# A change to a kernel

A Trainium2 kernel in raw Bass. Each change is traced through the code before it is run; then its result is given, and at the end why.

## The kernel

This version passes the check below. Parts that the changes do not touch are left out, as marked.

~~~python
from contextlib import ExitStack
import numpy as np
import concourse.bass as bass
from concourse import mybir
F32 = mybir.dt.float32
F32R = mybir.dt.float32r
U32 = mybir.dt.uint32
I32 = mybir.dt.int32
ALU = mybir.AluOpType
ACT = mybir.ActivationFunctionType
AX = mybir.AxisListType
P = 128
NB = 8
NU = 2 * NB
TOK = 256
NT = TOK // P
D = 288
H = 16
# ... lines 19 to 34 stand in the diff
EPS1 = 1e-12
EXP_SET, GELU_SETS = "exp_and_others", ("gelu_and_others", "gelu_apprx_tanh_and_others")
M0, M1, S0, S1, V0, V1, W0, W1 = range(8)
PASSES = ((0, 0, P), (1, 1, P), (0, 3, P), (1, 4, P), (3, 0, P), (4, 1, P), (2, 2, KREM))
COL_BLOCKS = ((0, BLK), (BLK, 2 * BLK), (2 * BLK, 3 * BLK), (3 * BLK, 4 * BLK), (4 * BLK, QKW))
def wait(eng, sem, value):
    if value > 0:
        eng.wait_ge(sem, value)
def is_unit(u):
    return 0 <= u < NU
def layer_of(u):
    return u // NB
def n_half(u):
# ... lines 48 to 53 stand in the diff
VAR_BASE = [sum(VAR_STEPS[:q]) for q in range(len(NORMS))]
def build(nc, A, out):
    with ExitStack() as ctx:
        sb = lambda name, shape, dt=F32: ctx.enter_context(nc.sbuf_tensor(name, shape, dt))
        sem = lambda name: ctx.enter_context(nc.semaphore(name))
# ... lines 59 to 75 stand in the diff
        xp = sb("xp", [P, NT, D])
        xr = sb("xr", [P, 2, NT, D])
        bn = sb("bn", [P, 2, NT, 6])
        mv = sb("mv", [P, 2, NT, 2])
        vtmp = sb("vtmp", [P, 2, NT])
        vtmp2 = sb("vtmp2", [P, 2, NT])
        rstd = sb("rstd", [P, 2, NT])
        z = sb("z", [P, NT, ZW])
# ... lines 84 to 87 left out
        res = sb("res", [P, NT, D])
        stack = sb("stack", [P, 2, 2, H // 2 * TOK], F32R)
        qk_h = sb("qk_h", [P, 5 * TOK], F32R)
        qk_l = sb("qk_l", [P, 5 * TOK], F32R)
        qk_row = sb("qk_row", [P, NT, QKW])
        sq = sb("sq", [P, QKW])
        ss = sb("ss", [P, NT, 2 * H])
        rs = sb("rs", [P, NT, 2 * H])
        rt = sb("rt", [P, NT, 2 * H])
        mx = sb("mx", [P, NT * H])
        nm = sb("nm", [2 * H, TOK], F32R)
        prob = sb("prob", [P, RING, 2 * TOK])
        v_sb = sb("v_sb", [P, 2, NT * H, 32])
        o_sb = sb("o_sb", [P, 4, TOK])
        rcp = sb("rcp", [P, NT, H])
        o_row = sb("o_row", [P, NT, ZW])
        with ExitStack() as at:
            sw = lambda name, shape, dt=F32R: at.enter_context(nc.sbuf_tensor(name, shape, dt))
            wqkv = sw("wqkv", [P, 5, 3 * D])
            wproj = sw("wproj", [P, 5, D])
            w1 = sw("w1", [P, 5, F])
            w2 = sw("w2", [P, 2, NM, D])
            g_hi = sw("g_hi", [P, NM, TOK])
            g_lo = sw("g_lo", [P, NM, TOK])
            g_y = sw("g_y", [P, 2, 3, TOK], F32)
        with ExitStack() as at:
            sw = lambda name, shape: at.enter_context(nc.sbuf_tensor(name, shape, F32))
            wqkv_raw = sw("wqkv_raw", [P, 5, 3 * D])
            wproj_raw = sw("wproj_raw", [P, 5, D])
            w1_raw = sw("w1_raw", [P, 5, F])
            w2_raw = sw("w2_raw", [P, 2, NM, D])
# ... lines 119 to 130 stand in the diff
        ps = ctx.enter_context(nc.psum_tensor("ps", [P, 8, 512], F32))
# ... lines 132 to 142 stand in the diff
        wt_done, wr_done = sem("wt_done"), sem("wr_done")
        xp_in, xr_in = sem("xp_in"), [sem("xr_in0"), sem("xr_in1")]
        gate_a_in, gate_m_in = sem("gate_a_in"), sem("gate_m_in")
        stack_in, nm_in, v_in = ([sem(f"{s}{p}") for p in range(2)] for s in ("stack_in", "nm_in", "v_in"))
        v_out, stored = sem("v_out"), sem("stored")
        bn_done, aggr_done, var_done, rstd_done = (sem(s) for s in ("bn_done", "aggr_done", "var_done", "rstd_done"))
        z_done, zt_ps, y_done, hi_done, rem_done, lo_done = (
            sem(s) for s in ("z_done", "zt_ps", "y_done", "hi_done", "rem_done", "lo_done"))
        qk_ps, qkr_ps, qkh_done, qkl_done = (sem(s) for s in ("qk_ps", "qkr_ps", "qkh_done", "qkl_done"))
        row_done, sq_done, ss_done, rs_chain, norm_done, ht_ps = (
            sem(s) for s in ("row_done", "sq_done", "ss_done", "rs_chain", "norm_done", "ht_ps"))
        v_ps, v_done = sem("v_ps"), sem("v_done")
        ordq_done, ordk_done, wide_done = sem("ordq_done"), sem("ordk_done"), sem("wide_done")
        mx_ps, mx_done, nt_ps, nm_done = (sem(s) for s in ("mx_ps", "mx_done", "nt_ps", "nm_done"))
        sc_ps, exp_done, av_ps, osb_done = (sem(s) for s in ("sc_ps", "exp_done", "av_ps", "osb_done"))
        ot_ps, rcp_done, orow_done, or_ps, ohi_done, olo_done = (
            sem(s) for s in ("ot_ps", "rcp_done", "orow_done", "or_ps", "ohi_done", "olo_done"))
        pj_ps, gated_done, x_att = (sem(s) for s in ("pj_ps", "gated_done", "x_att"))
        f1_ps, gelu_done, ghi_done, glo_done = (sem(s) for s in ("f1_ps", "gelu_done", "ghi_done", "glo_done"))
        f2_ps, f2g_done, x_mlp = (sem(s) for s in ("f2_ps", "f2g_done", "x_mlp"))
        def q_of(u, phase):
            return NORM_AT[("attention", "mlp")[phase], u]
        def stacked(u):
            if layer_of(u) == 0:
                return stack_in[0], 16 * STACK_DMAS * (u + 1)
            return stack_in[u % 2], 16 * STACK_DMAS * ((u - NB) // 2 + 1 + (NB if u % 2 == 0 else 0))
        block = ctx.enter_context(nc.Block())
# ... lines 170 to 181 stand in the diff
            def load_xp(u):
                b = u % NB
                if u > 0:
                    sp.wait_ge(z_done, 4 * q_of(u - 1, 0) + 4)
                for half in range(NT):
                    if layer_of(u) == 0:
                        src = A["x"][b, P * half:P * half + P, :].rearrange("(j r) d -> r j d", r=H)
                    else:
                        sp.wait_ge(stored, 16 * (b + 1))
                        src = x_mid[b, P * half:P * half + P, :]
                    sp.dma_start(xp[:, half, :], src).then_inc(xp_in, 16)
            def load_xr(u):
# ... lines 194 to 196 left out
                src = A["x"] if layer_of(u) == 0 else x_mid
                sp.dma_start(xr[:, u % 2, :, :], src[b].rearrange("(t p) d -> p t d", p=P)).then_inc(xr_in[u % 2], 16)
# ... lines 199 to 204 left out
            def store_x(u):
                to = x_mid if layer_of(u) == 0 else out
                sp.wait_ge(x_mlp, 2 * u + 2)
                sp.dma_start(to[u % NB].rearrange("(t p) d -> p t d", p=P), xr[:, u % 2, :, :]).then_inc(stored, 16)
            def store_gates(layer):
                sp.wait_ge(rows_set, 2 * layer + 2)
                wait(sp, tanh_done, layer)
                sp.dma_start(gates_dram[layer].rearrange("b g d -> b (g d)"), ada_rows[layer]).then_inc(gates_out, 16)
            def stack_rows(u, side):
# ... lines 214 to 219 left out
                sp.wait_ge(qkh_done, 3 * u + 1 + side)
                for half in range(2):
                    for part, tile in enumerate((qk_h, qk_h, qk_l) if side == 0 else (qk_h, qk_l, qk_h)):
                        if tile is qk_l:
                            sp.wait_ge(qkl_done, 3 * u + 1 + side)
                        rows = slice(64 * half + DH * part, 64 * half + DH * part + DH)
                        cols = tile[0:BLK, 2 * TOK * side:2 * TOK * (side + 1)]
                        if layer_of(u) == 0:
                            to = stack[rows, par, side, 0:14 * P].rearrange("d (h a t) -> d h a t", h=7, a=2)
                            src = cols.rearrange("r (a f t) -> r a f t", a=2, f=2)[:, :, half, :]
                        else:
                            to = stack[rows, par, side, 0:7 * TOK].rearrange("d (h t) -> d h t", h=7)
                            src = cols[:, half * TOK:(half + 1) * TOK]
                        sp.dma_start(to.bitcast(F32), src.bitcast(F32)).then_inc(stacked(u)[0], 16)
            def stack_tail(u):
# ... lines 235 to 237 left out
                for side in range(2):
                    for half in range(2):
                        for part, tile in enumerate((qk_h, qk_h, qk_l) if side == 0 else (qk_h, qk_l, qk_h)):
                            rows = slice(64 * half + DH * part, 64 * half + DH * part + DH)
                            if layer_of(u) == 0:
                                to = stack[rows, par, side, 14 * P:16 * P].rearrange("d (h t) -> d h t", h=2)
                                src = tile[2 * DH * side:2 * DH * (side + 1), 4 * TOK + half * P:4 * TOK + (half + 1) * P]
                            else:
                                to = stack[rows, par, side, 7 * TOK:8 * TOK]
                                src = tile[2 * DH * side + half:2 * DH * (side + 1):2, 4 * TOK:5 * TOK]
                            sp.dma_start(to.bitcast(F32), src.bitcast(F32)).then_inc(stacked(u)[0], 16)
            def max_rows(u):
                par = u % 2
                sp.wait_ge(nm_done, u + 1)
                for half in range(2):
                    if layer_of(u) == 0:
                        row, src = stack[64 * half + KMAX:64 * half + KSUM, 1, 0, :], nm[H * half:H * half + H, 0:P]
                    else:
                        row, src = stack[64 * half + KMAX:64 * half + KSUM, par, 0, :], nm[8 * half:8 * half + 8, :]
                    sp.dma_start(row.bitcast(F32), src.bitcast(F32)).then_inc(nm_in[par], 16)
            def clear_pattern(u):
# ... lines 259 to 262 left out
                for half in range(2):
                    sp.dma_start(stack[64 * half + KDATA:64 * half + KMAX, u % 2, 1, :].rearrange("p (h t) -> p h t", t=P).bitcast(F32),
                                 apart_r[:, 2, :].unsqueeze(1).to_broadcast([8, H, P]).bitcast(F32)).then_inc(zero_in, 16)
            def v_to_groups(u):
# ... lines 267 to 269 left out
                for half in range(2):
                    sp.dma_start(v_dram[par].rearrange("(j f r) d -> f r j d", f=2, r=H)[half], v_row[:, half, :]).then_inc(v_out, 16)
                sp.wait_ge(v_out, 32 * u + 32)
                wait(sp, av_ps, 4 * (u - 1))
# ... lines 274 to 288 stand in the diff
                    sp.dma_start(stack[64 * half + KDATA:64 * half + KMAX, 0, side, :].rearrange("p (h t) -> p h t", t=P).bitcast(F32),
                                 apart_r[:, side, :].unsqueeze(1).to_broadcast([8, H, P]).bitcast(F32)).then_inc(fill_in, 16)
                sp.dma_start(stack[64 * half + KMAX:64 * half + KSUM, 0, 1, :].rearrange("p (h t) -> p h t", t=P).bitcast(F32),
                             ones_r[0:1, :].unsqueeze(1).to_broadcast([1, H, P]).bitcast(F32)).then_inc(fill_in, 16)
            def step(n):
# ... lines 294 to 296 left out
                if is_unit(X) and layer_of(X) == 1:
                    if X - NB < 2:
                        clear_pattern(X)
                    stack_rows(X, 0)
                    stack_rows(X, 1)
# ... lines 302 to 312 stand in the diff
                    sp.wait_ge(f2_ps, 2 * NB)
                    load_w2(1)
                if is_unit(O):
                    load_gate_m(O)
# ... lines 317 to 322 left out
                if is_unit(S):
                    load_xr(S)
                if is_unit(R) and layer_of(R) == 0:
# ... lines 326 to 341 stand in the diff
                    store_gates(1)
                    sp.wait_ge(gates_out, 32)
            for n in range(-2, NU + 2):
# ... lines 345 to 347 left out
        def _(pool):
            def norm_scale(u, phase):
                q = q_of(u, phase)
                k = phase
                pool.wait_ge(aggr_done, 2 * q + 2)
                if layer_of(u) == 0:
                    pool.tensor_tensor(vtmp[:, k, :], mv[:, k, :, 1], floor[:, :], ALU.add).then_inc(var_done, 1)
                    pool.wait_ge(var_done, VAR_BASE[q] + 1)
                else:
                    pool.tensor_tensor(vtmp2[:, k, :], mv[:, k, :, 0], mv[:, k, :, 0], ALU.mult).then_inc(var_done, 1)
                    pool.wait_ge(var_done, VAR_BASE[q] + 1)
                    pool.tensor_tensor(vtmp2[:, k, :], vtmp2[:, k, :], mv[:, k, :, 1], ALU.add).then_inc(var_done, 1)
# ... lines 360 to 363 left out
            def h_lo(u, phase):
# ... lines 365 to 368 left out
            def add_attention(u, t):
# ... lines 370 to 372 left out
                pool.tensor_tensor(xr[:, u % 2, t, :], xr[:, u % 2, t, :], res[:, t, :], ALU.add).then_inc(x_att, 1)
            def add_mlp(u, t):
                pool.wait_ge(f2g_done, 2 * u + t + 1)
                pool.tensor_tensor(xr[:, u % 2, t, :], xr[:, u % 2, t, :], res[:, t, :], ALU.add).then_inc(x_mlp, 1)
# ... lines 377 to 380 left out
            def qk_norm(u, t):
# ... lines 382 to 384 left out
                scale = rs[:, t, 0:28].rearrange("p (b h) -> p b h", b=4)
                pool.tensor_tensor(main, main, scale.unsqueeze(2).to_broadcast([P, 4, DH, 7]), ALU.mult)
                rest = qk_row[:, t, 4 * BLK:QKW].rearrange("p (s d i) -> p s d i", s=2, d=DH)
                scale = rs[:, t, 28:32].rearrange("p (s i) -> p s i", s=2)
                pool.tensor_tensor(rest, rest, scale.unsqueeze(2).to_broadcast([P, 2, DH, 2]), ALU.mult).then_inc(norm_done, 1)
            def blocks_low(raw, w, layer, hi, lo):
                for blk in range(2):
                    pool.wait_ge(hi, 2 * layer + blk + 1)
# ... lines 393 to 398 left out
            def step(n):
# ... lines 400 to 431 left out
                if n == -2:
                    blocks_low(wproj_raw, wproj, 0, wp_hi, wp_lo)
                if n == -1:
                    blocks_low(w1_raw, w1, 0, w1_hi, w1_lo)
# ... lines 436 to 439 left out
            pool.memset(neg_half[:, :], -0.5).then_inc(pool_set, 1)
            pool.wait_ge(pool_set, 1)
            pool.memset(stack[:, 0, :, :].rearrange("p a t -> p (a t)").bitcast(F32), 0.0)
            pool.memset(v_sb[:, :, :, DH + 1:32].rearrange("p a t e -> p (a t) e"), 0.0)
            pool.memset(v_sb[:, :, :, DH:DH + 1].rearrange("p a t e -> p (a t) e"), 1.0).then_inc(set_up, 1)
            blocks_low(wqkv_raw, wqkv, 0, wq_hi, wq_lo)
            for n in range(-2, NU + 2):
# ... lines 447 to 454 stand in the diff
                    end = min(c + QKW, width)
                    wait(act, wr_done, tmp)
                    act.activation(sq[0:KREM, 0:end - c].bitcast(F32R), raw[0:KREM, 2, c:end], ACT.Copy).then_inc(wt_done, 1)
                    tmp += 1
            def w2_high(layer):
                act.wait_ge(w2_in, 48 * (layer + 1))
                for c in range(3):
                    m = slice(3 * c, 3 * c + 3)
                    act.activation(w2[:, 0, m, :], w2_raw[:, 1, m, :], ACT.Copy).then_inc(w2_hi, 1)
            def modulate(u, phase):
                q = q_of(u, phase)
                wait(act, rem_done, q)
                wait(act, lo_done, q)
                act.wait_ge(mod_set, (1 if phase == 0 else 2) if layer_of(u) == 0 else 3)
                for blk in range(3):
                    rows = P if blk < 2 else 3 * REM
                    act.wait_ge(zt_ps, 2 * q + (1 if blk < 2 else 2))
                    src = ps[0:rows, M0, blk * TOK:(blk + 1) * TOK] if blk < 2 else ps[0:rows, M1, 0:TOK]
                    b = u % NB
                    act.activation(y[0:rows, blk, :], src, ACT.Identity, bias=mod[0:rows, layer_of(u), 2 * phase, blk, b:b + 1],
                                   scale=mod[0:rows, layer_of(u), 2 * phase + 1, blk, b:b + 1]).then_inc(y_done, 1)
            def qk_high(u, part):
# ... lines 477 to 482 left out
                rows, cols = (BLK, 2 * TOK) if part < 2 else (4 * DH, TOK)
                bank = (S0, S1, S0)[part] if layer_of(u) == 0 else W1
                act.activation(qk_h[0:rows, 2 * TOK * part:2 * TOK * part + cols], ps[0:rows, bank, 0:cols], ACT.Copy,
                               scale=qk_gain[0:rows, layer_of(u), part:part + 1]).then_inc(qkh_done, 1)
# ... lines 487 to 500 left out
            def values_out(u, t):
# ... lines 502 to 505 left out
                else:
                    wait(act, av_ps, 4 * (u - 1))
                    act.activation(v_sb[:, u % 2, t * H:(t + 1) * H, 0:DH],
                                   ps[:, (V0, V1)[t], 0:D].rearrange("p (h d) -> p h d", h=H), ACT.Copy).then_inc(v_done, 1)
# ... lines 510 to 541 left out
            def negate_max(u):
                act.wait_ge(nt_ps, u + 1)
                wait(act, nm_in[(u - 1) % 2], 32 * ((u - 1) // 2 + 1) if u > 0 else 0)
                rows, cols = (2 * H, P) if layer_of(u) == 0 else (H, TOK)
                act.activation(nm[0:rows, 0:cols], ps[0:rows, M0, 0:cols], ACT.Copy, scale=-1.0).then_inc(nm_done, 1)
# ... lines 547 to 555 left out
            def step(n):
# ... lines 557 to 587 left out
                if is_unit(S):
                    o_copy(S, 1)
                chunk(6)
# ... lines 591 to 603 stand in the diff
                if is_unit(S):
                    o_copy(S, 2)
                if is_unit(X) and layer_of(X) == 0:
# ... lines 607 to 629 left out
                if is_unit(O):
                    g_high(O, 2)
                if G == 7:
# ... lines 633 to 648 stand in the diff
        def _(dve):
            def blocks_rest(raw, w, tmp, width):
                for c in range(0, width, QKW):
                    end = min(c + QKW, width)
                    tmp += 1
                    dve.wait_ge(wt_done, tmp)
                    dve.scalar_tensor_tensor(out=w[0:KREM, 2, c:end], in0=sq[0:KREM, 0:end - c], scalar=mask_w[0:KREM, 0:1],
                                             in1=raw[0:KREM, 2, c:end], op0=ALU.mult, op1=ALU.add).then_inc(wr_done, 1)
            def conditions(layer, part):
                dve.wait_ge(ada_ps, 1 if (layer, part) == (0, 0) else 3 * layer + 3)
# ... lines 659 to 691 stand in the diff
                    if phase == 0:
                        if t == 0:
                            dve.wait_ge(xp_in, 32 * (u + 1))
                        src = xp[:, t, :]
                    else:
                        dve.wait_ge(x_att, 2 * u + t + 1)
                        src = xr[:, u % 2, t, :]
                    dve.bn_stats(bn[:, phase, t, :], src).then_inc(bn_done, 1)
                for t in range(NT):
                    dve.wait_ge(bn_done, 2 * q + t + 1)
                    dve.bn_aggr(mv[:, phase, t, :], bn[:, phase, t, :]).then_inc(aggr_done, 1)
            def normalize(u, phase):
                q = q_of(u, phase)
                dve.wait_ge(rstd_done, q + 1)
                wait(dve, zt_ps, 2 * q)
                for t in range(NT):
                    src = xp[:, t, :] if phase == 0 else xr[:, u % 2, t, :]
                    rest = z[:, t, 2 * P:ZW].rearrange("p (a r) -> p a r", a=3)
                    wide = src[:, 2 * P:D].unsqueeze(1).to_broadcast([P, 3, REM])
                    for to, x_in in ((z[:, t, 0:2 * P], src[:, 0:2 * P]), (rest, wide)):
                        if layer_of(u) == 0:
                            ins = dve.tensor_scalar(to, x_in, mv[:, phase, t, 0:1], rstd[:, phase, t:t + 1],
                                                    ALU.subtract, ALU.mult)
# ... lines 715 to 717 left out
            def h_hi(u, phase):
# ... lines 719 to 724 left out
                dve.tensor_copy(hs[:, phase, 0:3, :], y[:, :, :]).then_inc(hi_done, 1)
# ... lines 726 to 729 left out
            def qk_low(u, part):
                dve.wait_ge(qkh_done, 3 * u + part + 1)
                rows, cols = (BLK, 2 * TOK) if part < 2 else (4 * DH, TOK)
                bank = (S0, S1, S0)[part] if layer_of(u) == 0 else W1
                at = slice(2 * TOK * part, 2 * TOK * part + cols)
                dve.scalar_tensor_tensor(out=qk_l[0:rows, at], in0=ps[0:rows, bank, 0:cols],
                                         scalar=qk_gain[0:rows, layer_of(u), part:part + 1], in1=qk_h[0:rows, at].bitcast(F32),
                                         op0=ALU.mult, op1=ALU.subtract).then_inc(qkl_done, 1)
# ... lines 738 to 768 left out
            def maxima(u, e):
# ... lines 770 to 772 left out
                src = ps[:, (M0, M1)[e % 2], :]
# ... lines 774 to 822 left out
            def step(n):
# ... lines 824 to 883 left out
                if n == -2:
                    blocks_rest(wproj_raw, wproj, 2, D)
                    conditions(0, 1)
                    gate_rows(0)
                if n == -1:
# ... lines 889 to 917 stand in the diff
            dve.scalar_tensor_tensor(out=b2[0:2, :, :].rearrange("p a d -> p (a d)"), in0=sq[0:2, 0:2 * D], scalar=mask_b[0:2, 0:1],
                                     in1=b2_raw, op0=ALU.mult, op1=ALU.add).then_inc(b2_chain, 1)
            for n in range(-2, NU + 2):
                step(n)
        @block.tensor
# ... lines 923 to 931 stand in the diff
                    phases = (1,)
                else:
                    phases = (0, 1) if part == 0 else ()
# ... lines 935 to 941 stand in the diff
                    for kind in range(2 * phase, 2 * phase + 2):
                        for blk in range(3):
# ... lines 944 to 950 stand in the diff
                if phases:
                    ins.then_inc(ada_ps, 1)
                if part == 1:
# ... lines 954 to 960 stand in the diff
            def transpose_z(u, phase):
                q = q_of(u, phase)
                pe.wait_ge(z_done, 4 * q + 4)
                wait(pe, y_done, 3 * q)
                for blk in range(2):
                    for t in range(NT):
                        ins = pe.transpose(ps[:, M0, blk * TOK + t * P:blk * TOK + (t + 1) * P],
                                           z[:, t, blk * P:(blk + 1) * P], ident[:, :])
                ins.then_inc(zt_ps, 1)
                for t in range(NT):
                    ins = pe.transpose(ps[0:3 * REM, M1, t * P:(t + 1) * P],
                                       z[:, t, 2 * P:ZW], ident[:, :])
                ins.then_inc(zt_ps, 1)
            def o_transpose(u):
                pe.wait_ge(osb_done, 4 * u + 4)
                pe.wait_ge(v_done, 2 * min(u + 3, NU))
                for t in range(NT):
                    for g in range(4):
                        ins = pe.transpose(ps[:, (V0, V1)[t], g * P:(g + 1) * P], o_sb[:, g, t * P:(t + 1) * P], ident[:, :])
# ... lines 980 to 998 left out
            def project(u, t):
# ... lines 1000 to 1004 left out
                rows_product((M0, M1)[t], 1, t, wproj, slice(0, D)).then_inc(pj_ps, 1)
            def qk_block(u, i):
                lo, hi = COL_BLOCKS[i]
                at = (S0, 0) if i in (0, 4) else (S0, TOK) if i == 1 else (S1, 0) if i == 2 else (S1, TOK)
                to = ps[0:hi - lo, at[0], at[1]:at[1] + TOK]
# ... lines 1010 to 1026 left out
            def heads_transpose(u, part):
# ... lines 1028 to 1034 left out
                for i in ((0, 1) if part < 2 else (0,)):
                    lo, hi = COL_BLOCKS[2 * part + i]
# ... lines 1037 to 1082 left out
            def scores(u, k):
                par = u % 2
                base = n_half(u)
                if k == 0:
                    pe.wait_ge(nm_in[par], 32 * (u // 2 + 1))
                    last = min(u + 1, NU - 1)
# ... lines 1089 to 1111 left out
            def prob_v(u, g):
# ... lines 1113 to 1123 left out
                if layer_of(u) == 0:
                    pe.wait_ge(exp_done, base + 2 * g + 2)
                    for half in range(2):
                        for c in range(4):
                            to = ps[32 * c:32 * c + 32, bank, at:at + TOK].rearrange("p (h f j) -> p f h j", f=2, j=8)[:, half, :, :]
# ... lines 1129 to 1171 left out
            def step(n):
# ... lines 1173 to 1258 left out
                if is_unit(X):
                    transpose_max(X)
                if n == -2:
                    condition(0, 1)
# ... lines 1263 to 1270 stand in the diff
def kernel(**inputs):
    import concourse.bacc as bacc
    from concourse.bass_utils import run_bass_kernel_spmd as run
    a = {k: np.asarray(v) for k, v in inputs.items()}
    f32 = np.float32
    def blocks(w):
        t = np.zeros((P, 3, w.shape[1]), f32)
        t[:, 0], t[:, 1] = w[0:P], w[P:2 * P]
# ... lines 1279 to 1334 stand in the diff
    build(nc, A, out)
    r = run(nc, [{f"in_{k}": v for k, v in ins.items()}], core_ids=[0])
    return r.results[0]["out"]
~~~

## The check

Each version is built for the chip and then run in the instruction-level simulator with its race detector on. The run must end, and the outputs must be finite and agree with the reference within bounds. A version can fail by a data race, a semaphore race, a deadlock, NaN or inf, wrong values, a read of memory that it has not written, or a refusal by the build. The simulator fills memory that was never written with NaN and refuses most reads of bytes that still belong to an earlier tile.

## Change 1, to the kernel above

~~~diff
--- before.py
+++ after.py
@@ -19,16 +19,22 @@
 DH = D // H
 F = 4 * D
 NM = F // P
+BH = 7
+GH, NG = 4, 4
+TG = 8
+NGT = TOK // TG
 REM = D - 2 * P
 ZW = 2 * P + 3 * REM
 KREM = 3 * REM + 2
-BLK = 7 * DH
+BLK = BH * DH
 QKW = 2 * D
 KDATA = 3 * DH
 KMAX = KDATA + 8
 KSUM = KMAX + 1
 RING = 8
-ADA = 6 * D
+ADA_KIND = 2 * P + 3 * REM
+ADA = 4 * ADA_KIND + 2 * D
+COND = 6 * D
 STACK_DMAS = 24
 BIG = 2.0 ** 100
 EPS0 = 1e-6
@@ -48,6 +54,14 @@
     return 8 * u if u <= NB else 8 * NB + 16 * (u - NB)
 def n_chunks(u):
     return 4 if layer_of(u) == 0 else 8
+def proj_rows():
+    rows = [(3, 0, 0, 0, 4, 0, DH), (3, 72, 1, 0, 3, 0, DH), (3, 126, 1, 3, 1, 0, 2),
+            (4, 0, 1, 3, 1, 2, 16), (4, 16, 2, 0, 4, 0, DH), (4, 88, 3, 0, 2, 0, DH), (4, 124, 3, 2, 1, 0, 4)]
+    for r in range(3):
+        rows += [(2, REM * r, 3, 2, 1, 4, 14), (2, REM * r + 14, 3, 3, 1, 0, DH)]
+    return rows
+PROJ_ROWS = proj_rows()
+WQ_DMAS, WP_DMAS, W_DMAS = 9, len(PROJ_ROWS) + 2, 3
 NORMS = [key for n in range(-2, NU + 2) for key in (("attention", n + 2), ("mlp", n - 1)) if is_unit(key[1])]
 NORM_AT = {key: q for q, key in enumerate(NORMS)}
 VAR_STEPS = [1 if layer_of(u) == 0 else 3 for _, u in NORMS]
@@ -59,17 +73,16 @@
         ident = sb("ident", [P, P])
         mask_w = sb("mask_w", [P, 1])
         mask_b = sb("mask_b", [P, 1])
-        gains = sb("gains", [P, 7])
+        gains = sb("gains", [P, 4])
+        of_q = sb("of_q", [P, 1])
+        of_k = sb("of_k", [P, 1])
         qk_gain = sb("qk_gain", [P, 2, 3])
         neg_half = sb("neg_half", [P, NT])
         floor = sb("floor", [P, NT])
-        pad = sb("pad", [P, NT])
-        ada_bt = sb("ada_bt", [P, 2, 4, 3])
         mod = sb("mod", [P, 2, 4, 3, NB])
         c_t = sb("c_t", [P, 3, NB])
         c_e = sb("c_e", [P, 3, NB])
         s_c = sb("s_c", [P, 3, NB])
-        apart = sb("apart", [8, 2, P])
         apart_r = sb("apart_r", [8, 3, P], F32R)
         ones_r = sb("ones_r", [P, P], F32R)
         b2 = sb("b2", [P, 2, D], F32R)
@@ -119,12 +132,12 @@
         with ExitStack() as at:
             sw = lambda name, shape: at.enter_context(nc.sbuf_tensor(name, shape, F32))
             sw("ada_gap", [P, 5 * (3 * D + D + F)])
-            ada_w1 = sw("ada_w1", [P, 3, ADA])
-            ada_w0 = sw("ada_w0", [P, 3, ADA])
-            ada_brow = sw("ada_brow", [P, QKW])
+            ada_w1 = sw("ada_w1", [P, 3, COND])
+            ada_w0 = sw("ada_w0", [P, 3, COND])
+            apart = sw("apart", [TG, 2, TOK])
         ada_w = (ada_w0, ada_w1)
         ada_rows = (o_row[0:NB, :, :].rearrange("p a d -> p (a d)")[:, 0:2 * D], res[0:NB, :, :].rearrange("p a d -> p (a d)"))
-        mod_chain, pool_set = sem("mod_chain"), sem("pool_set")
+        pool_set = sem("pool_set")
         b2_raw = o_sb[0:2, :, :].rearrange("p a t -> p (a t)")[:, 0:2 * D]
         b2_hi = sq[0:2, 0:2 * D].bitcast(F32R)
         v_row = qk_row[:, :, 0:D]
@@ -132,11 +145,12 @@
         x_mid = nc.dram_tensor("x_mid", (NB, TOK, D), F32, kind="Internal").ap()
         v_dram = nc.dram_tensor("v_scratch", (2, TOK, D), F32, kind="Internal").ap()
         gates_dram = nc.dram_tensor("gates_scratch", (2, NB, 2, D), F32, kind="Internal").ap()
-        const_in, c_in, bias_in, gain_set, c_chain = (sem(s) for s in ("const_in", "c_in", "bias_in", "gain_set", "c_chain"))
+        const_in, c_in, bias_in, gain_chain, c_chain = (
+            sem(s) for s in ("const_in", "c_in", "bias_in", "gain_chain", "c_chain"))
         set_up, b2_chain, fill_in, zero_in = (sem(s) for s in ("set_up", "b2_chain", "fill_in", "zero_in"))
         ada_in = [[sem(f"ada_in{l}{p}") for p in range(2)] for l in range(2)]
-        brow_in, ada_ps, mod_set, rows_set, tanh_done, gates_out = (
-            sem(s) for s in ("brow_in", "ada_ps", "mod_set", "rows_set", "tanh_done", "gates_out"))
+        ada_ps, mod_set, rows_set, tanh_done, gates_out = (
+            sem(s) for s in ("ada_ps", "mod_set", "rows_set", "tanh_done", "gates_out"))
         wq_in, wp_in, w1_in, w2_in = (sem(s) for s in ("wq_in", "wp_in", "w1_in", "w2_in"))
         wq_hi, wp_hi, w1_hi, w2_hi = (sem(s) for s in ("wq_hi", "wp_hi", "w1_hi", "w2_hi"))
         wq_lo, wp_lo, w1_lo, w2_lo = (sem(s) for s in ("wq_lo", "wp_lo", "w1_lo", "w2_lo"))
@@ -170,12 +184,35 @@
         @block.sync
         def _(sp):
             def load_ada(layer, part):
-                cols = slice(0, 2 * D) if part == 0 else slice(2 * D, ADA)
-                sp.dma_start(ada_w[layer][:, :, cols], A[f"ada_w{layer}"][:, :, cols]).then_inc(ada_in[layer][part], 16)
-            def load_blocks(raw, name, layer, w_in):
-                w = A[f"{name}{layer}"]
+                to, w, b, done = ada_w[layer], A[f"ada_w{layer}"], A[f"ada_b{layer}"], ada_in[layer][part]
+                kinds = slice(2 * part, 2 * part + 2)
+                by_kind = lambda ap: ap.rearrange("p (k c) -> p k c", k=4)[:, kinds, 0:D]
+                for i in range(3):
+                    rows = P if i < 2 else REM
+                    sp.dma_start(by_kind(to[0:rows, i, 0:4 * D]), by_kind(w[0:rows, i, 0:4 * ADA_KIND])).then_inc(done, 16)
+                sp.dma_start(by_kind(to[REM:REM + 1, 2, 0:4 * D]), by_kind(b[0:1, 0:4 * ADA_KIND])).then_inc(done, 16)
+                if part == 1:
+                    sp.dma_start(to[:, 0:2, 4 * D:COND], w[:, 0:2, 4 * ADA_KIND:ADA]).then_inc(done, 16)
+                    sp.dma_start(to[0:REM, 2, 4 * D:COND], w[0:REM, 2, 4 * ADA_KIND:ADA]).then_inc(done, 16)
+                    sp.dma_start(to[REM:REM + 1, 2, 4 * D:COND], b[0:1, 4 * ADA_KIND:ADA]).then_inc(done, 16)
+            def load_w1(layer):
                 for blk, slot in ((0, 3), (1, 4), (2, 2)):
-                    sp.dma_start(raw[:, slot, :], w[:, blk, :]).then_inc(w_in, 16)
+                    sp.dma_start(w1_raw[:, slot, :], A[f"w1{layer}"][:, blk, :]).then_inc(w1_in, 16)
+            def load_wqkv(layer):
+                for blk, slot in ((0, 3), (1, 4), (2, 2)):
+                    to, w = wqkv_raw[:, slot, :], A[f"wqkv{layer}"][:, blk, :]
+                    sides = w[:, 0:QKW].rearrange("p (s c) -> p s c", s=2)
+                    sp.dma_start(to[:, 0:4 * BLK].rearrange("p (s c) -> p s c", s=2), sides[:, :, 0:2 * BLK]).then_inc(wq_in, 16)
+                    sp.dma_start(to[:, 4 * BLK:QKW].rearrange("p (s c) -> p s c", s=2), sides[:, :, 2 * BLK:D]).then_inc(wq_in, 16)
+                    sp.dma_start(to[:, QKW:3 * D], w[:, QKW:3 * D]).then_inc(wq_in, 16)
+            def load_wproj(layer):
+                w = A[f"wproj{layer}"]
+                heads = w.rearrange("(j e) g n -> g j e n", j=GH)
+                for slot, row, g, j, nj, d, nd in PROJ_ROWS:
+                    src = heads[g, j:j + nj, d:d + nd, :] if nj > 1 else heads[g, j, d:d + nd, :]
+                    sp.dma_start(wproj_raw[row:row + nj * nd, slot, :], src).then_inc(wp_in, 16)
+                for row in (3 * REM, 3 * REM + 1):
+                    sp.dma_start(wproj_raw[row:row + 1, 2, :], w[DH:DH + 1, 0, :]).then_inc(wp_in, 16)
             def load_w2(layer):
                 for c in range(3):
                     sp.dma_start(w2_raw[:, 1, 3 * c:3 * c + 3, :], A[f"w2{layer}"][:, 3 * c:3 * c + 3, :]).then_inc(w2_in, 16)
@@ -274,15 +311,14 @@
                 sp.dma_start(v_sb[:, par, :, 0:DH],
                              v_dram[par].rearrange("(j g) (h d) -> h j g d", j=8, h=H)).then_inc(v_in[par], 16)
             sp.dma_start(c_t[:, :, :], A["c_t"]).then_inc(c_in, 16)
-            for tile, name in ((ident, "ident"), (mask_w, "mask_w"), (mask_b, "mask_b"), (gains, "gains"), (apart, "apart"),
-                               (ada_bt, "ada_bt")):
+            for tile, name in ((ident, "ident"), (mask_w, "mask_w"), (gains, "gains"), (apart, "apart")):
                 sp.dma_start(tile[...], A[name]).then_inc(const_in, 16)
             load_xp(0)
             load_ada(0, 0)
-            load_blocks(wqkv_raw, "wqkv", 0, wq_in)
-            sp.dma_start(b2_raw, A["b2"]).then_inc(bias_in, 16)
+            load_wqkv(0)
+            for layer in range(2):
+                sp.dma_start(b2_raw[:, layer * D:(layer + 1) * D], A[f"b2{layer}"][0:2, :]).then_inc(bias_in, 16)
             load_ada(0, 1)
-            sp.dma_start(ada_brow[0:NB, :], A["ada_brow"][0]).then_inc(brow_in, 16)
             sp.wait_ge(set_up, 3)
             for half in range(2):
                 for side in range(2):
@@ -302,11 +338,11 @@
                     stack_tail(X)
                 if O == 7:
                     sp.wait_ge(pj_ps, 2 * NB)
-                    load_blocks(wproj_raw, "wproj", 1, wp_in)
+                    load_wproj(1)
                 if is_unit(R + 1):
                     load_xp(R + 1)
                 if n == -2:
-                    load_blocks(wproj_raw, "wproj", 0, wp_in)
+                    load_wproj(0)
                 if is_unit(S):
                     load_gate_a(S)
                 if G == 7:
@@ -326,16 +362,15 @@
                     v_to_groups(R)
                 if R == 7:
                     sp.wait_ge(v_ps, 2 * NB)
-                    load_blocks(wqkv_raw, "wqkv", 1, wq_in)
+                    load_wqkv(1)
                 if O == 7:
                     sp.wait_ge(f1_ps, NM * NB)
-                    load_blocks(w1_raw, "w1", 1, w1_in)
+                    load_w1(1)
                 if n == -2:
                     load_ada(1, 0)
                     load_ada(1, 1)
-                    load_blocks(w1_raw, "w1", 0, w1_in)
+                    load_w1(0)
                     store_gates(0)
-                    sp.dma_start(ada_brow[0:NB, :], A["ada_brow"][1]).then_inc(brow_in, 16)
                 if n == -1:
                     sp.wait_ge(ada_ps, 6)
                     load_w2(0)
@@ -447,8 +482,8 @@
                 step(n)
         @block.scalar
         def _(act):
-            def blocks_high(raw, w, layer, w_in, hi, tmp, width):
-                act.wait_ge(w_in, 48 * (layer + 1))
+            def blocks_high(raw, w, layer, w_in, dmas, hi, tmp, width):
+                act.wait_ge(w_in, 16 * dmas * (layer + 1))
                 for blk in range(2):
                     act.activation(w[:, blk, :], raw[:, 3 + blk, :], ACT.Copy).then_inc(hi, 1)
                 for c in range(0, width, QKW):
@@ -591,13 +626,13 @@
                 if is_unit(O):
                     modulate(O, 1)
                 if R == 8:
-                    blocks_high(wqkv_raw, wqkv, 1, wq_in, wq_hi, 5, 3 * D)
+                    blocks_high(wqkv_raw, wqkv, 1, wq_in, WQ_DMAS, wq_hi, 5, 3 * D)
                 if O == 7:
                     act.wait_ge(ss_done, 2 * (R - NB))
-                    blocks_high(wproj_raw, wproj, 1, wp_in, wp_hi, 7, D)
+                    blocks_high(wproj_raw, wproj, 1, wp_in, WP_DMAS, wp_hi, 7, D)
                 if O == 8:
                     act.wait_ge(ss_done, 2 * (R - NB))
-                    blocks_high(w1_raw, w1, 1, w1_in, w1_hi, 8, F)
+                    blocks_high(w1_raw, w1, 1, w1_in, W_DMAS, w1_hi, 8, F)
                 chunk(7)
                 if is_unit(X) and layer_of(X) == 0:
                     order_q(X, 0)
@@ -633,16 +668,16 @@
                     w2_high(1)
                 if n == -2:
                     act.wait_ge(b2_chain, 2)
-                    blocks_high(wproj_raw, wproj, 0, wp_in, wp_hi, 2, D)
+                    blocks_high(wproj_raw, wproj, 0, wp_in, WP_DMAS, wp_hi, 2, D)
                 if n == -1:
-                    blocks_high(w1_raw, w1, 0, w1_in, w1_hi, 3, F)
+                    blocks_high(w1_raw, w1, 0, w1_in, W_DMAS, w1_hi, 3, F)
                     act.wait_ge(rows_set, 4)
                     act.activation(ada_rows[1], ada_rows[1], ACT.Tanh).then_inc(tanh_done, 1)
                 if n == 0:
                     w2_high(0)
             act.wait_ge(c_in, 16)
             act.activation(c_e[:, :, :], c_t[:, :, :], ACT.Exp, scale=-1.0).then_inc(c_chain, 1)
-            blocks_high(wqkv_raw, wqkv, 0, wq_in, wq_hi, 0, 3 * D)
+            blocks_high(wqkv_raw, wqkv, 0, wq_in, WQ_DMAS, wq_hi, 0, 3 * D)
             for n in range(-2, NU + 2):
                 step(n)
         @block.vector
@@ -659,33 +694,26 @@
                 for phase in ((0,) if layer == 0 and part == 0 else (1,) if layer == 0 else (0, 1)):
                     if layer == 1 and part == 1:
                         break
-                    kinds = slice(2 * phase, 2 * phase + 2)
                     src = ps[:, W0, 6 * NB * phase:6 * NB * (phase + 1)].rearrange("p (k c b) -> p k c b", k=2, c=3)
-                    dve.tensor_tensor(mod[:, layer, kinds, 0:2, :], src[:, :, 0:2, :],
-                                      ada_bt[:, layer, kinds, 0:2].unsqueeze(3).to_broadcast([P, 2, 2, NB]),
-                                      ALU.add).then_inc(mod_chain, 1)
+                    shift, scale = mod[:, layer, 2 * phase, :, :], mod[:, layer, 2 * phase + 1, :, :]
+                    dve.tensor_copy(shift[:, 0:2, :], src[:, 0, 0:2, :])
                     for r in range(3):
-                        dve.tensor_tensor(mod[REM * r:REM * r + REM, layer, kinds, 2, :], src[0:REM, :, 2, :],
-                                          ada_bt[0:REM, layer, kinds, 2].unsqueeze(2).to_broadcast([REM, 2, NB]),
-                                          ALU.add).then_inc(mod_chain, 1)
-                    count[0] += 4
-                    dve.wait_ge(mod_chain, count[0])
-                    for blks in (slice(0, 2), slice(2, 3)):
-                        rows = P if blks.start == 0 else 3 * REM
-                        scale = mod[0:rows, layer, 2 * phase + 1, blks, :]
+                        rows = slice(REM * r, REM * r + REM)
+                        dve.tensor_copy(shift[rows, 2, :], src[0:REM, 0, 2, :])
+                    for rows, of, blks in [(slice(0, P), slice(0, P), slice(0, 2))] + [
+                            (slice(REM * r, REM * r + REM), slice(0, REM), slice(2, 3)) for r in range(3)]:
                         if layer == 0:
-                            last = dve.tensor_scalar(scale, scale, 1.0, None, ALU.add)
+                            last = dve.tensor_scalar(scale[rows, blks, :], src[of, 1, blks, :], 1.0, None, ALU.add)
                         else:
-                            last = dve.tensor_scalar(scale, scale, 1.0, gains[0:rows, phase:phase + 1], ALU.add, ALU.mult)
+                            last = dve.tensor_scalar(scale[rows, blks, :], src[of, 1, blks, :], 1.0, gains[of, phase:phase + 1],
+                                                     ALU.add, ALU.mult)
                 if not (layer == 1 and part == 1):
                     last.then_inc(mod_set, 1)
             def gate_rows(layer):
-                dve.wait_ge(brow_in, 16 * (layer + 1))
                 dve.wait_ge(ada_ps, 3 * layer + 3)
                 for i in range(2):
                     src = ps[0:NB, W0, 96:96 + D] if i == 0 else ps[0:NB, W1, 0:D]
-                    dve.tensor_tensor(ada_rows[layer][:, i * D:(i + 1) * D], src, ada_brow[0:NB, i * D:(i + 1) * D],
-                                      ALU.add).then_inc(rows_set, 1)
+                    dve.tensor_copy(ada_rows[layer][:, i * D:(i + 1) * D], src).then_inc(rows_set, 1)
             def stats(u, phase):
                 q = q_of(u, phase)
                 for t in range(NT):
@@ -889,29 +917,40 @@
                     conditions(1, 0)
                     gate_rows(1)
                     blocks_rest(w1_raw, w1, 3, F)
-            count = [0]
             dve.memset(y[:, 2, :], 1.0)
             dve.memset(hs[:, 1, 2, :].bitcast(F32), 1.0)
             dve.memset(ones_r[:, :].bitcast(F32), 1.0)
             dve.memset(b2[:, :, :].bitcast(F32), 0.0).then_inc(set_up, 1)
             dve.memset(qk_gain[:, 0, 0:1], float(DH) ** -0.5)
             dve.memset(qk_gain[:, 0, 1:2], 1.0)
-            dve.wait_ge(const_in, 16 * 6)
-            dve.tensor_copy(apart_r[:, 0:2, :], apart[:, :, :])
-            dve.tensor_scalar(apart_r[:, 2, :], apart[:, 0, :], 0.0, None, ALU.mult).then_inc(set_up, 1)
-            dve.tensor_copy(qk_gain[:, 0, 2:3], gains[:, 5:6])
+            dve.wait_ge(const_in, 16 * 4)
+            for side in range(2):
+                dve.tensor_copy(apart_r[:, side, :].rearrange("p (r j) -> p r j", j=TG),
+                                apart[:, side, :].rearrange("p (j g) -> p g j", j=TG)[:, 0:H, :])
+            dve.tensor_scalar(apart_r[:, 2, :], apart[:, 0, 0:P], 0.0, None, ALU.mult).then_inc(set_up, 1)
+            dve.tensor_scalar(mask_b[:, :], ident[:, 1:2], -1.0, None, ALU.mult)
+            dve.tensor_reduce(of_q[:, :], ident[:, 0:2 * DH], AX.X, ALU.add).then_inc(gain_chain, 1)
             dve.tensor_copy(qk_gain[:, 1, 0:1], gains[:, 2:3])
-            dve.tensor_scalar(qk_gain[:, 1, 1:2], gains[:, 3:4], float(DH) ** 0.5, None, ALU.mult)
-            dve.tensor_tensor(qk_gain[:, 1, 2:3], gains[:, 4:5], gains[:, 6:7], ALU.mult).then_inc(gain_set, 1)
+            dve.tensor_scalar(qk_gain[:, 1, 1:2], gains[:, 3:4], float(DH) ** 0.5, None, ALU.mult).then_inc(gain_chain, 1)
+            dve.wait_ge(gain_chain, 2)
+            dve.tensor_scalar(of_k[:, :], of_q[:, :], -1.0, 1.0, ALU.mult, ALU.add).then_inc(gain_chain, 1)
+            dve.wait_ge(gain_chain, 3)
+            for layer in range(2):
+                dve.tensor_scalar(qk_gain[:, layer, 2:3], of_q[:, :], qk_gain[:, layer, 0:1], None, ALU.mult).then_inc(gain_chain, 1)
+                dve.wait_ge(gain_chain, 4 + 2 * layer)
+                dve.scalar_tensor_tensor(out=qk_gain[:, layer, 2:3], in0=of_k[:, :], scalar=qk_gain[:, layer, 1:2],
+                                         in1=qk_gain[:, layer, 2:3], op0=ALU.mult, op1=ALU.add).then_inc(gain_chain, 1)
             dve.wait_ge(c_chain, 1)
             dve.tensor_scalar(c_e[:, :, :], c_e[:, :, :], 1.0, None, ALU.add).then_inc(c_chain, 1)
             dve.wait_ge(c_chain, 2)
             dve.reciprocal(c_e[:, :, :], c_e[:, :, :]).then_inc(c_chain, 1)
             dve.wait_ge(c_chain, 3)
             dve.tensor_tensor(s_c[:, :, :], c_e[:, :, :], c_t[:, :, :], ALU.mult).then_inc(c_chain, 1)
+            dve.wait_ge(c_chain, 4)
+            dve.memset(s_c[REM:REM + 1, 2, :], 1.0).then_inc(c_chain, 1)
             conditions(0, 0)
             blocks_rest(wqkv_raw, wqkv, 0, 3 * D)
-            dve.wait_ge(bias_in, 16)
+            dve.wait_ge(bias_in, 32)
             dve.wait_ge(wr_done, 2)
             dve.tensor_copy(b2_hi, b2_raw).then_inc(b2_chain, 1)
             dve.wait_ge(b2_chain, 1)
@@ -923,9 +962,8 @@
         def _(pe):
             def condition(layer, part):
                 w = ada_w[layer]
-                pe.wait_ge(c_chain, 4)
-                for p in range(part + 1):
-                    pe.wait_ge(ada_in[layer][p], 16)
+                pe.wait_ge(c_chain, 5)
+                pe.wait_ge(ada_in[layer][part], 16 * (4, 7)[part])
                 if layer == 0 and part == 0:
                     phases = (0,)
                 elif layer == 0:
@@ -935,7 +973,7 @@
                 if layer == 0 and part == 1:
                     pe.wait_ge(mod_set, 1)
                 if layer == 1 and part == 0:
-                    pe.wait_ge(ada_in[1][1], 16)
+                    pe.wait_ge(ada_in[1][1], 16 * 7)
                     pe.wait_ge(mod_set, 2)
                     pe.wait_ge(rows_set, 2)
                 for phase in phases:
@@ -944,7 +982,7 @@
                             at = 6 * NB * phase + ((kind % 2) * 3 + blk) * NB
                             c = kind * D + blk * P
                             for i in range(3):
-                                rows = P if i < 2 else REM
+                                rows = P if i < 2 else REM + 1
                                 m = P if blk < 2 else REM
                                 ins = pe.matmul(ps[0:m, W0, at:at + NB], w[0:rows, i, c:c + m], s_c[0:rows, i, :],
                                                 start=(i == 0), stop=(i == 2))
@@ -954,7 +992,7 @@
                     for g in range(2):
                         to = ps[0:NB, W0, 96:96 + D] if g == 0 else ps[0:NB, W1, 0:D]
                         for i in range(3):
-                            rows = P if i < 2 else REM
+                            rows = P if i < 2 else REM + 1
                             ins = pe.matmul(to, s_c[0:rows, i, :], w[0:rows, i, (4 + g) * D:(5 + g) * D],
                                             start=(i == 0), stop=(i == 2))
                     ins.then_inc(ada_ps, 1 if layer == 0 else 2)
@@ -1263,8 +1301,8 @@
                 if n == -1:
                     condition(1, 0)
                     condition(1, 1)
-            pe.wait_ge(const_in, 16 * 6)
-            pe.wait_ge(gain_set, 1)
+            pe.wait_ge(const_in, 16 * 4)
+            pe.wait_ge(gain_chain, 7)
             condition(0, 0)
             for n in range(-2, NU + 2):
                 step(n)
@@ -1279,56 +1317,46 @@
         for r in range(3):
             t[REM * r:REM * (r + 1), 2] = w[2 * P:]
         return t
-    def with_bias(w, b):
-        t = blocks(w)
-        t[3 * REM:KREM, 2] = b
-        return t
-    heads = (range(0, 14, 2), range(1, 14, 2), range(14, 16))
-    order = [[h * DH + d for d in range(DH) for h in blk] for blk in heads]
-    cols = np.array(order[0] + order[1] + [D + o for o in order[0] + order[1]] + order[2] + [D + o for o in order[2]]
-                    + list(range(2 * D, 3 * D)))
+    order = [h * DH + d for blk in (range(0, 2 * BH, 2), range(1, 2 * BH, 2), range(2 * BH, H)) for d in range(DH) for h in blk]
+    cols = np.array(order + [D + o for o in order] + list(range(2 * D, 3 * D)))
     kinds = (0, 1, 3, 4)
-    ada_cols = np.array([j for kind in kinds + (2, 5) for j in range(kind * D, (kind + 1) * D)])
+    ada_cols = [j for kind in kinds for j in list(range(kind * D, (kind + 1) * D)) + list(range(kind * D + 2 * P, (kind + 1) * D)) * 2]
+    ada_cols = np.array(ada_cols + list(range(2 * D, 3 * D)) + list(range(5 * D, 6 * D)))
     ins = {"x": np.ascontiguousarray(a["x"])}
-    ada_bt = np.zeros((P, 2, 4, 3), f32)
     for layer in range(2):
         g = lambda name: a[f"L{layer}_cond_{name}"]
         turn = (lambda w: w) if layer == 0 else (lambda w: w.T)
-        ins[f"wqkv{layer}"] = with_bias(turn(g("qkv_w"))[:, cols], g("qkv_b")[cols])
-        ins[f"wproj{layer}"] = with_bias(turn(g("proj_w")), g("proj_b"))
-        ins[f"w1{layer}"] = with_bias(turn(g("fc1_w")), g("fc1_b"))
+        wqkv = blocks(turn(g("qkv_w"))[:, cols])
+        wqkv[3 * REM:KREM, 2] = g("qkv_b")[cols]
+        w1 = blocks(turn(g("fc1_w")))
+        w1[3 * REM:KREM, 2] = g("fc1_b")
+        wproj = np.zeros((P, NG, D), f32)
+        pw = turn(g("proj_w")).reshape(NG, GH, DH, D)
+        for j in range(GH):
+            wproj[32 * j:32 * j + DH] = pw[:, j].transpose(1, 0, 2)
+        wproj[DH, 0] = g("proj_b")
+        ins[f"wqkv{layer}"], ins[f"w1{layer}"], ins[f"wproj{layer}"] = wqkv, w1, wproj
         ins[f"w2{layer}"] = np.ascontiguousarray(turn(g("fc2_w")).reshape(NM, P, D).transpose(1, 0, 2))
+        ins[f"b2{layer}"] = np.ascontiguousarray(np.broadcast_to(g("fc2_b"), (P, D)))
         ada = np.zeros((P, 3, ADA), f32)
         aw = turn(g("ada_w"))[:, ada_cols]
         ada[:, 0], ada[:, 1], ada[0:REM, 2] = aw[0:P], aw[P:2 * P], aw[2 * P:]
         ins[f"ada_w{layer}"] = ada
-        for i, kind in enumerate(kinds):
-            b = g("ada_b")[kind * D:(kind + 1) * D]
-            ada_bt[:, layer, i, 0], ada_bt[:, layer, i, 1] = b[0:P], b[P:2 * P]
-            ada_bt[0:3 * REM, layer, i, 2] = np.tile(b[2 * P:], 3)
-    ins["ada_bt"] = ada_bt
-    ins["ada_brow"] = np.ascontiguousarray(np.stack(
-        [np.broadcast_to(a[f"L{layer}_cond_ada_b"][ada_cols[4 * D:]], (NB, 2 * D)) for layer in range(2)]))
-    b2 = np.concatenate([a[f"L{layer}_cond_fc2_b"] for layer in range(2)])
-    ins["b2"] = np.ascontiguousarray(np.broadcast_to(b2, (2, 2 * D)))
+        ins[f"ada_b{layer}"] = np.ascontiguousarray(np.broadcast_to(g("ada_b")[ada_cols], (NB, ADA)))
     c_t = np.zeros((P, 3, NB), f32)
     ct = a["cond_1152"].T
     c_t[:, 0], c_t[:, 1], c_t[0:REM, 2] = ct[0:P], ct[P:2 * P], ct[2 * P:]
     ins["c_t"] = c_t
-    own = np.arange(8)[:, None] == np.arange(P)[None, :] % 8
-    ins["apart"] = np.ascontiguousarray(np.stack([own.astype(f32), np.where(own, 0.0, -BIG).astype(f32)], axis=1))
+    own = (np.arange(TG)[:, None] == np.arange(TOK)[None, :] // NGT)
+    ins["apart"] = np.ascontiguousarray(np.broadcast_to(
+        np.stack([own.astype(f32), np.where(own, 0.0, -BIG).astype(f32)], axis=1), (TG, 2, TOK)))
     ins["ident"] = np.eye(P, dtype=f32)
     rows = np.arange(P)
+    ins["sumsel"] = (rows[:, None] == 32 * (rows[None, :] // 32) + DH).astype(f32)
+    ins["mask_x"] = -((rows >= 2 * REM) & (rows < 3 * REM)).astype(f32)[:, None]
     ins["mask_w"] = -(((rows >= REM) & (rows < 2 * REM)) | (rows == KREM - 1)).astype(f32)[:, None]
-    ins["mask_b"] = -(rows == 1).astype(f32)[:, None]
-    of_q = rows < 2 * DH
-    gains = np.zeros((P, 7), f32)
-    for i, k in enumerate(("g1", "g2", "qg", "kg")):
-        gains[:, i] = a[f"L1_cond_{k}"]
-    gains[:, 4] = np.where(of_q, gains[:, 2], gains[:, 3])
-    gains[:, 5] = np.where(of_q, float(DH) ** -0.5, 1.0)
-    gains[:, 6] = np.where(of_q, 1.0, float(DH) ** 0.5)
-    ins["gains"] = gains
+    ins["gains"] = np.ascontiguousarray(np.broadcast_to(
+        np.concatenate([a[f"L1_cond_{k}"] for k in ("g1", "g2", "qg", "kg")]), (P, 4)))
     nc = bacc.Bacc("TRN2", target_bir_lowering=False, num_devices=1)
     A = {k: nc.dram_tensor(f"in_{k}", v.shape, F32, kind="ExternalInput").ap() for k, v in ins.items()}
     out = nc.dram_tensor("out", (NB, TOK, D), F32, kind="ExternalOutput").ap()
~~~

### Trace

1. The hunks, in order.
   - Constants: BH, GH, NG, TG=8, NGT=32, ADA_KIND=352, ADA=1984, COND=1728. With D=288, DH=18, REM=32 and KREM=98.
   - `proj_rows` and the DMA counts 9, 15 and 3.
   - SBUF: `gains` is [P,4]; `of_q` and `of_k` are new; `pad` and `ada_bt` go; `apart` moves to the overlaid region in place of `ada_brow`.
   - Semaphores: `gain_chain` replaces `gain_set`; `mod_chain` and `brow_in` go.
   - SP: new loads for ada, wqkv, wproj, w1 and b2; four constant tiles.
   - ACT: `blocks_high` takes a DMA count.
   - DVE: `conditions`, `gate_rows` and the set-up code.
   - PE: contraction of 33 rows, new waits.
   - Host: new input layouts.

2. Overlay of `apart`. `ada_gap` is 11520 floats, which covers wqkv, wproj and w1 (5*(864+288+1152)=11520). `ada_w1` (5184) covers w2 (2*9*288=5184). `ada_w0` (5184) covers g_hi, g_lo (4608) and 576 floats of g_y. `apart` is 512 floats, landing on g_y's 576..1088 of 1536. Can g_y be written before DVE has read `apart`? The reads precede the `gain_chain` increments on DVE's FIFO, and PE starts with `pe.wait_ge(gain_chain, 7)`; any g_y data depends on PE products. Ordered. The region ends lower than before.

3. `apart_r` values. The input is own[p,c] = (p == c//32). Viewed "(j g)" with j=8, g=32, permuted to (g, j) and cut to 16, element r*8+j is (p == j). The old table was p == c%8, the same. Row 2 is `apart[:, 0, 0:P]` times zero. Shapes are [8,16,8] on both sides. `set_up` still reaches 3: two increments on DVE, one on Pool.

4. Constants. Tiles ident, mask_w, gains and apart give 64, and both `const_in` waits are 16*4. `mask_b` has no DMA now; it is ident column 1 times -1, so -1 at partition 1, written long before the b2 instruction, with several DVE waits on later DVE instructions between.

5. `gain_chain`. The reduce makes 1, the layer-1 k gain makes 2, `of_k` makes 3. Layer 0: tensor_scalar 4, wait 4, scalar_tensor_tensor 5. Layer 1: 6, wait 4+2=6, then 7. PE waits for 7. Is any pointer scalar read stale? `qk_gain[:, 0, 0:1]` and `[:, 0, 1:2]` are memsets ahead of the reduce, and `[:, 1, 0:1]` is copied ahead of the increment to 2; `wait_ge(gain_chain, 2)` stands before the readers. The Trainium skill's VectorE page says a semaphore or one intervening op removes a stale same-engine read-after-write; its PSUM page calls the VectorE queue strict FIFO, so a later completion covers earlier ones. `of_k` is waited on at 3.

6. Gain values. `of_q` sums ident columns 0..35, so 1 for partitions below 36. Layer 0 column 2 is DH^-0.5 for q and 1 for k. Layer 1 is qg for q and kg*sqrt(DH) for k. Both equal the removed gains 5 and 4*6. The host concatenation needs one-element arrays for the four gains; (P,4) fits only that. The old assignment shows neither shape, so this stays an unprinted point.

7. `load_ada`. Part 0 issues three weight DMAs and one bias DMA: 64. Part 1 issues four and three: 112. PE waits `16 * (4, 7)[part]`. For (0,1), part 0 was already awaited by condition(0,0). For (1,0), both are awaited. The view with k=4 has c=288 in SBUF and c=352 in DRAM, cut to 0:D; bias row 32 is filled for kinds 0..1, 2..3 and the two gates.

8. Does the 33rd row read anything unwritten? Weights fill partitions 0..31 of block 2 and the bias partition 32, over the columns each part uses. `s_c[32, 2]` is the product first (c_t is wholly loaded, zero there), then `wait_ge(c_chain, 4)` and a memset to 1.0 make 5; `condition` waits 5. The memset starts at partition 32 and touches one partition. K=33 and M=32 or 8 are within the array. Bias therefore enters each group exactly once, at i=2.

9. `conditions`. For blk 2, PE writes partitions 0..31 only, and the copies read `src[0:REM, 0, 2, :]` into partitions 32r. Scale instructions read PSUM directly and write mod, with `gains[of, ...]` on the same partitions as the source. With no in-place update left, the removed `mod_chain` wait guarded nothing that remains. `mod_set` sits on the last instruction of the FIFO, so its increment covers the shift copies too. Counts: 1 after (0,0), 2 after (0,1), 3 for layer 1, matching `modulate`. A VectorE instruction here has one PSUM input, which the PSUM page permits.

10. `gate_rows`. The removed wait covered `ada_brow` only, which is gone. `ada_ps` goes 1, 2, 3 in layer 0 and 4, 6 in layer 1; the waits are 3 and 6. PE does not touch W0 for layer 1 before `mod_set` 2 and `rows_set` 2.

11. `load_wqkv`. New columns are q blocks 0,1,2 (126,126,36), then k, then v. The DMAs put q 0:252 and k 0:252 in 0:504, the two tails of 36 in 504:576, v in 576:864. That is the old order. Three per block makes 9; ACT waits 144 and 288. Layer 1's DMAs start only after `v_ps` 16, so they cannot meet the first wait.

12. `load_wproj`. The host puts head 4g+j at partitions 32j..32j+17 of group g, and `heads` is [g, j, 32, n]. Slot 3: 72+54+2=128. Slot 4: 16+72+36+4=128, with head 7 continuing at d=2 and head 14 taking d 0..3. Slot 2, each r: 14 rows from d=4 of head 14, then 18 of head 15, so 32. Bias rows 96 and 97 come from partition 18, group 0. Count 13+2=15, as WP_DMAS.

13. Is the DMA [4,18,288] into [72,288] refused? The kernel already moves `nm[H * half:H * half + H, 0:P]` ([16,128]) into one row of 2048, and a four-dimensional v_dram view into [128,32,18]. There, unequal shapes with equal order are accepted. Partitions step in dim 0 only.

14. Partitions 98..127 of `wproj_raw` slot 2 are no longer loaded. Are they read? ACT and DVE use `raw[0:KREM, 2, c:end]`, and PASSES gives slot 2 only KREM rows. Pool's low pass loops blk in range(2); its body is left out. No printed read.

15. b2: two DMAs of [2,288] fill the two column halves, 32 in all, and DVE waits 32. Inputs `sumsel` and `mask_x` are merely unused. No printed line reads `pad`, `ada_bt` or `count`; left-out lines cannot be checked.

16. Forecast. No fault was found. The riskiest new access is the 33rd contraction row, closed by `pe.wait_ge(c_chain, 5)` and the full DMA counts; next is `apart` over g_y, closed by `pe.wait_ge(gain_chain, 7)`. The remaining risk lies in unseen uses of removed names and in the gain array shapes. A pass is expected.

Verdict before the run: it passes the check (chance of passing: 83 in 100).

### Result

The version passed the check. It also gave the right result on a Trainium2 chip.

## Why change 1 passed

A near version failed with a data race:

~~~text
RaceCondition: Single-core race (core 0)
WRITE(ada_w0) without proper synchronization with prior op WRITE(ada_w0) that updates ada_in00 to 48, but this WRITE only waited on ada_in00 >= 0. Both are SDMA packets (numbered per (queue, engine) ring, over the whole run, in the order their producers registered them): prior is packets on HWDGE queue of SP (qSPDynamicHW) engines 0,1,2,3,4,5,6,7,8,9,10,11,12,13,14,15 (#9 on engine 0); current is packets on HWDGE queue of SP (qSPDynamicHW) engines 0,1 (#10 on engine 0): the two DMAs spray these bytes over their engines differently (or the simulator does not know which engine moves which byte o [cut]
[cut]
~~~

From that version to this one:

~~~diff
--- before.py
+++ after.py
@@ -189,8 +189,10 @@
                 by_kind = lambda ap: ap.rearrange("p (k c) -> p k c", k=4)[:, kinds, 0:D]
                 for i in range(3):
-                    sp.dma_start(by_kind(to[:, i, 0:4 * D]), by_kind(w[:, i, 0:4 * ADA_KIND])).then_inc(done, 16)
+                    rows = P if i < 2 else REM
+                    sp.dma_start(by_kind(to[0:rows, i, 0:4 * D]), by_kind(w[0:rows, i, 0:4 * ADA_KIND])).then_inc(done, 16)
                 sp.dma_start(by_kind(to[REM:REM + 1, 2, 0:4 * D]), by_kind(b[0:1, 0:4 * ADA_KIND])).then_inc(done, 16)
                 if part == 1:
-                    sp.dma_start(to[:, :, 4 * D:COND], w[:, :, 4 * ADA_KIND:ADA]).then_inc(done, 16)
+                    sp.dma_start(to[:, 0:2, 4 * D:COND], w[:, 0:2, 4 * ADA_KIND:ADA]).then_inc(done, 16)
+                    sp.dma_start(to[0:REM, 2, 4 * D:COND], w[0:REM, 2, 4 * ADA_KIND:ADA]).then_inc(done, 16)
                     sp.dma_start(to[REM:REM + 1, 2, 4 * D:COND], b[0:1, 4 * ADA_KIND:ADA]).then_inc(done, 16)
             def load_w1(layer):
@@ -962,5 +964,5 @@
                 w = ada_w[layer]
                 pe.wait_ge(c_chain, 5)
-                pe.wait_ge(ada_in[layer][part], 16 * (4, 6)[part])
+                pe.wait_ge(ada_in[layer][part], 16 * (4, 7)[part])
                 if layer == 0 and part == 0:
                     phases = (0,)
@@ -972,5 +974,5 @@
                     pe.wait_ge(mod_set, 1)
                 if layer == 1 and part == 0:
-                    pe.wait_ge(ada_in[1][1], 16 * 6)
+                    pe.wait_ge(ada_in[1][1], 16 * 7)
                     pe.wait_ge(mod_set, 2)
                     pe.wait_ge(rows_set, 2)
~~~

The place that could most easily break is the bias row. It is a separate DMA into partition 32 of block 2, in the buffer the weight DMAs fill, and nothing orders the two.

What keeps it right is `rows = P if i < 2 else REM`. The weight DMA of block 2 covers partitions 0 to 31 and the bias DMA `to[REM:REM + 1, 2, 0:4 * D]` covers 32, so no byte is written twice. The gates have the same split, `to[0:REM, 2, 4 * D:COND]`, which makes part 1 seven DMAs and PE's wait `16 * (4, 7)[part]`, 112.

The near version's weight DMA took all 128 partitions. Its message fits: the prior write brings `ada_in00` to 48, the third weight DMA, and the current one waited on 0 and uses engines 0 and 1. That is likely the bias DMA, whose slowest dimension above 1 is the two kinds. Zeros from the host could then have landed over the bias. Its gate DMA overlapped its gate bias in the same way; the printed message does not name that pair.

The rule comes from the message and from the Trainium skill's DMA page: two DMAs on one queue that write the same bytes are not ordered, and the full completion semaphore gives an order.

The chip run of this version was right. The near version on a chip: not run.

The trace in hindsight. Steps 7 and 8 decided it, but partly: step 8 notes "Weights fill partitions 0..31 of block 2 and the bias partition 32" only to show that the 33rd row was written. The trace never asked whether the weight and bias DMAs write the same bytes, which was the main risk.

Step 8 is incomplete in "K=33 and M=32 or 8": for `blk < 2` M is also 128.

Step 16 is incomplete: `pe.wait_ge(c_chain, 5)` and the full DMA counts order PE's read of the 33rd row, but the near version had that wait and its own full counts, 4 and 6, and still raced between two writes. The disjoint partitions close that race.

The other counts hold on recount: 64 and 112, `gain_chain` 7, 15 and 9 DMAs, `apart` over 576..1088 of `g_y`.

The result settles the gain array shapes of step 6 for this input, the [4,18,288] into [72,288] DMA of step 13, and the unseen uses of removed names in step 15. Step 14 rested partly on Pool's left-out body.

To carry over. When a bias or constant row is moved into a tile by its own DMA, check that the DMA filling the rest of the tile leaves those bytes out, or that a wait on its full count stands between, since one queue does not order them.
